# A change to a kernel

A Trainium2 kernel in raw Bass. Each change is traced through the code before it is run; then its result is given, and at the end why.

## The inputs

From the reference program:

~~~python
kernel_name = 'mk_flamingo_gated_d1_seqx_r2_41d4cf'
~~~

The reference program's inputs, by name, type and shape:

~~~text
x: float32 [4, 2048, 512]
ctx_1024: float32 [4, 77, 512]
mask_1x1xSxS2_ik0: int32 [1, 1, 2048, 77]
g_xattn: float32 [1]
g_ffn: float32 [1]
L0_xattn_wq: float32 [512, 512]
L0_xattn_bq: float32 [512]
L0_xattn_wk: float32 [512, 512]
L0_xattn_bk: float32 [512]
L0_xattn_wv: float32 [512, 512]
L0_xattn_bv: float32 [512]
L0_xattn_wo: float32 [512, 512]
L0_xattn_bo: float32 [512]
L0_ffn_clip_x: float32 [1]
L0_ffn_clip_down: float32 [1]
L0_ffn_w_gate: float32 [1408, 512]
L0_ffn_w_up: float32 [1408, 512]
L0_ffn_w_down: float32 [512, 1408]
~~~

## The kernel

This version passes the check below. Parts that the changes do not touch are left out, as marked.

~~~python
from contextlib import ExitStack
import numpy as np
import concourse.bass as bass
from concourse import mybir
from concourse.alu_op_type import AluOpType as ALU
f32 = mybir.dt.float32
f32r = mybir.dt.float32r
bf16 = mybir.dt.bfloat16
i8 = mybir.dt.int8
i32 = mybir.dt.int32
ACT = mybir.ActivationFunctionType
AX = mybir.AxisListType
B, S, D = 4, 2048, 512
KEYS = 77
H, DK = 16, 32
I = 1408
P = 128
TOK = 4 * P
CH = B * S // TOK
CB = S // TOK
DB = D // P
IB = I // P
HG = P // DK
G = H // HG
GK = HG * KEYS
HK = H * KEYS
ROWS = -(-GK // 3)
CUTS = [(r * ROWS, min(ROWS, GK - r * ROWS)) for r in range(3)]
NT = 3 * G
VP = -(-ROWS // 16) * 16
EPS = 1e-5
QMAX = 127.0
MASKED = -float(2 ** 60)
STEP = 256
STEPS = B * S // STEP
def wait(eng, sem, value):
    if not (isinstance(value, int) and value <= 0):
        eng.wait_ge(sem, value)
def wait_apart(eng, met_sem, met_value, sem, value):
    eng.wait_ge(met_sem, met_value)
    eng.wait_ge(sem, value)
def at_index(ap, axis, index):
    where = [slice(None)] * len(ap.shape)
    where[axis] = index if isinstance(index, int) else bass.ds(index, 1)
    got = ap[tuple(where)]
    return got if isinstance(index, int) else got.squeeze(axis)
def build(nc, x, ctx, mask, g_xattn, g_ffn, wq, bq, wk, bk, wv, bv, wo, bo, clip_x, clip_down,
          w_gate, w_up, w_down, out):
    stack = ExitStack()
    with stack:
        def sem(name):
            return stack.enter_context(nc.semaphore(name))
        size = {f32: 4, f32r: 4, i32: 4, bf16: 2, i8: 1}
        base = -(-nc.sbuf_base // 64) * 64
        def place(at, *tensors):
            made = []
            for name, shape, dt in tensors:
                made.append(nc.alloc_sbuf_tensor_at(name, shape, dt, offset=at))
                at += -(-int(np.prod(shape[1:])) * size[dt] // 32) * 32
            return [*made, at]
        (ident, identb, bq_sb, gates, wsc, sd, stat2, rstd2, gm, gmr, scl, hmax,
         newt, ve2, wam, small_end) = place(
            base,
            ("ident", [P, P], f32), ("identb", [P, P], bf16),
            ("bq_sb", [P, DB], f32),
            ("gates", [P, 4], f32),
            ("wsc", [P, 2, IB], f32),
            ("sd", [P, DB], f32),
            ("stat2", [P, 3, CH * 4], f32),
            ("rstd2", [P, CH * 4], f32),
            ("gm", [P, 2], f32), ("gmr", [P, 2], f32), ("scl", [P, 8], f32),
            ("hmax", [P, CH, 6], f32),
            ("newt", [P, 2, CH * 4], f32), ("ve2", [P, CH * 4], f32),
            ("wam", [P, 3, 2], f32))
        w_at = small_end
        W_T, Wd_T, w_end = place(w_at, ("W_T", [P, 2, DB, I], bf16), ("Wd_T", [P, IB, D], bf16))
        (raw, wi8, wbf, WqT_hi, WqT_lo, WoT_hi, WoT_lo, Kbd, Vbd, at) = place(
            w_end,
            ("raw", [P, I], f32), ("wi8", [P, I], i8), ("wbf", [P, I], bf16),
            ("WqT_hi", [P, DB, D], f32r), ("WqT_lo", [P, DB, D], f32r),
            ("WoT_hi", [P, DB, D], f32r), ("WoT_lo", [P, DB, D], f32r),
            ("Kbd", [P, 2, G, GK], f32r),
            ("Vbd", [VP, NT, P], f32))
        xnT_at = at
        xnT_hi, xnT_lo, at = place(at, ("xnT_hi", [P, DB, TOK], f32r), ("xnT_lo", [P, DB, TOK], f32r))
        oT_hi, oT_lo, _ = place(xnT_at, ("oT_hi", [P, DB, TOK], f32r), ("oT_lo", [P, DB, TOK], f32r))
        qT_at = at
        qT_hi, qT_lo, at = place(at, ("qT_hi", [P, DB, TOK], f32r), ("qT_lo", [P, DB, TOK], f32r))
        PT_at = at
        PT, at = place(at, ("PT", [ROWS, NT, TOK], f32))
        Pr_at = at
        Pr, at = place(at, ("Pr", [P, 4, HK], f32))
        xn_at = at
        (xn, xs, maskb, bo_sb, dscr, st1, mv1, ve1, y1, t1, r1, st2, mv2, mx, rs, ri, at) = place(
            at, ("xn", [P, 4, D], f32), ("xs", [P, 3, 4, D], f32), ("maskb", [P, S // P, KEYS], bf16),
            ("bo_sb", [P, D], f32), ("dscr", [P, D], f32),
            ("st1", [P, 4, 6], f32), ("mv1", [P, 4, 2], f32), ("ve1", [P, 4], f32), ("y1", [P, 4], f32),
            ("t1", [P, 4], f32), ("r1", [P, 4], f32), ("st2", [P, 4, 6], f32), ("mv2", [P, 3, 4], f32),
            ("mx", [P, 2, 8], f32), ("rs", [P, 2, H], f32), ("ri", [P, 2, H], f32))
        Kimg, _ = place(w_at, ("Kimg", [P, B, 2, G, GK], f32r))
        swk, swv, swq, _ = place(PT_at, ("swk", [P, DB, D], f32), ("swv", [P, DB, D], f32),
                                 ("swq", [P, DB, D], f32))
        Vimg, _ = place(PT_at, ("Vimg", [VP, B, NT, P], f32))
        swo, sctx, bk_sb, _ = place(Pr_at, ("swo", [P, DB, D], f32), ("sctx", [KEYS, B, D], f32),
                                    ("bk_sb", [P, DB], f32))
        WkT, WvT, _ = place(qT_at, ("WkT", [P, DB, D], f32), ("WvT", [P, DB, D], f32))
        ctxT, v_sb, bv_sb, _ = place(xnT_at, ("ctxT", [P, DB, B * KEYS], f32),
                                     ("v_sb", [KEYS, B, D], f32), ("bv_sb", [KEYS, D], f32))
        mask_i, _ = place(xn_at, ("mask_i", [P, S // P, KEYS], i32))
        xq_i8, xq, xqT, sil, hs, x2, at1 = place(
            w_end, ("xq_i8", [P, 4, D], i8), ("xq", [P, 4, D], bf16), ("xqT", [P, 2, DB, TOK], bf16),
            ("sil", [P, 2, TOK], f32), ("hs", [P, IB, TOK], f32), ("x2", [P, CH * 4, D], f32))
        hl, hi8, _ = place(w_end, ("hl", [P, 3, IB, STEP], f32), ("hi8", [P, 2, IB, STEP], i8))
        hq, y, sdrow, ones, _ = place(w_at, ("hq", [P, 2, IB, STEP], bf16), ("y", [P, 2, 2, D], f32),
                                      ("sdrow", [P, D], f32), ("ones", [P, P], f32))
        sdiag, _ = place(w_at + 2 * 2 * IB * STEP, ("sdiag", [P, D], f32))
        work = stack.enter_context(nc.psum_tensor("work", [P, 4, 512], f32))
        score = stack.enter_context(nc.psum_tensor("score", [P, 4, 512], f32))
        kimg_dram = nc.dram_tensor("kimg_dram", [P, B, 2 * G * GK], f32, kind="Internal").ap()
        vimg_dram = nc.dram_tensor("vimg_dram", [VP, B, NT * P], f32, kind="Internal").ap()
        x2_dram = nc.dram_tensor("x2_dram", [CH, P, 4, D], f32, kind="Internal").ap()
        h_dram = nc.dram_tensor("h_dram", [STEPS, P, IB, STEP], f32, kind="Internal").ap()
        x_in = x.rearrange("b s d -> (b s) d").rearrange("(c p j) d -> c p j d", p=P, j=4)
        x_out = out.rearrange("b s d -> (b s) d").rearrange("(c p j) d -> c p j d", p=P, j=4)
        wk_in, wv_in, wq_in, wo_in, ctx_in = map(sem, ("wk_in", "wv_in", "wq_in", "wo_in", "ctx_in"))
        small_in, mask_in, const_made, zero_made = map(sem, ("small_in", "mask_in", "const_made", "zero_made"))
        set_mm, set_hi, set_ev, gates_made = map(sem, ("set_mm", "set_hi", "set_ev", "gates_made"))
        kimg_out, vpiece, vimg_out, maskb_made, vzero = map(
            sem, ("kimg_out", "vpiece", "vimg_out", "maskb_made", "vzero"))
        x_loaded, k_loaded, v_loaded, x2_stored = map(sem, ("x_loaded", "k_loaded", "v_loaded", "x2_stored"))
        ln1_bn0, ln1_bn, ln1_step, ln1_log, ln1_pow, xn_made = map(
            sem, ("ln1_bn0", "ln1_bn", "ln1_step", "ln1_log", "ln1_pow", "xn_made"))
        xt_mm, xt_hi, xt_lo = map(sem, ("xt_mm", "xt_hi", "xt_lo"))
        q_mm, q_hi, q_lo = map(sem, ("q_mm", "q_hi", "q_lo"))
        s_mm, s_max, s_sub, exp_made, sum_made, ri_made, p_made = map(
            sem, ("s_mm", "s_max", "s_sub", "exp_made", "sum_made", "ri_made", "p_made"))
        pt_mm, pt_ev, o_mm, o_hi, o_lo = map(sem, ("pt_mm", "pt_ev", "o_mm", "o_hi", "o_lo"))
        y_mm, x_biased, x2_made = map(sem, ("y_mm", "x_biased", "x2_made"))
        ln2_bn, ln2_agg, ln2_dev, ln2_max, ln2_kept = map(
            sem, ("ln2_bn", "ln2_agg", "ln2_dev", "ln2_max", "ln2_kept"))
        raw_in, w_step, w_read, w_int, w_mm, w_ev = map(
            sem, ("raw_in", "w_step", "w_read", "w_int", "w_mm", "w_ev"))
        b1_step, b1_log, b1_pow, b1_red, xq_scaled = map(
            sem, ("b1_step", "b1_log", "b1_pow", "b1_red", "xq_scaled"))
        x2_in, xq_step, xq_made, xqt_mm, xqt_ev = map(
            sem, ("x2_in", "xq_step", "xq_made", "xqt_mm", "xqt_ev"))
        gu_mm, sil_made, h_made, h_max, f_end = map(sem, ("gu_mm", "sil_made", "h_made", "h_max", "f_end"))
        h_stored = [sem(f"h_stored{n}") for n in range(3)]
        b2_step, b2_red, sd_mm, sdrow_made = map(sem, ("b2_step", "b2_red", "sd_mm", "sdrow_made"))
        h_in = [sem(f"h_in{n}") for n in range(2)]
        hi8_made, hq_made, d_mm, y_scaled, y_made = map(
            sem, ("hi8_made", "hq_made", "d_mm", "y_scaled", "y_made"))
        y_out = [sem(f"y_out{n}") for n in range(2)]
        block = stack.enter_context(nc.Block())
        def slot(c, n):
            return c % n
        def tiles_of(t, n):
            return slice(t, t + n) if isinstance(t, int) else bass.ds(t, n)
        def heads(ap):
            return ap.rearrange("p g (h k) -> p g h k", k=KEYS)
        def pieces():
            for j in range(HG):
                for r, (lo, w) in enumerate(CUTS):
                    a, b = max(lo, j * KEYS), min(lo + w, (j + 1) * KEYS)
                    if a < b:
                        yield j, r, a - j * KEYS, b - j * KEYS, a - lo, b - lo
        LN1 = 9
        WS = 6
        GROUPS = [(0, 4), (4, 8), (8, IB)]
        PAIRS = -(-IB // 2)
        @block.sync
        def _(sp):
            def load_x(c):
                sp.dma_start(at_index(xs, 1, slot(c, 3)), at_index(x_in, 0, c)).then_inc(x_loaded, 16)
            def batch_of(c):
                return c // CB
            def load_k(c):
                sp.dma_start(Kbd[:].rearrange("p a g k -> p (a g k)").bitcast(f32),
                             at_index(kimg_dram, 1, batch_of(c))).then_inc(k_loaded, 16)
            def load_v(c):
                sp.dma_start(Vbd[:].rearrange("p t d -> p (t d)"),
                             at_index(vimg_dram, 1, batch_of(c))).then_inc(v_loaded, 16)
            def load_gate_up(i):
                for k, w in enumerate((w_gate, w_up)):
                    rows = at_index(w.rearrange("(i p) d -> i p d", p=P), 0, i)
                    sp.dma_start(raw[:, k * D:(k + 1) * D], rows).then_inc(raw_in, 16)
            def load_down(d):
                rows = at_index(w_down.rearrange("(d p) i -> d p i", p=P), 0, d)
                for k in range(2):
                    half = slice(k * I // 2, (k + 1) * I // 2)
                    sp.dma_start(raw[:, half], rows[:, half]).then_inc(raw_in, 16)
            def by_block(w):
                return w.rearrange("(m p) k -> p m k", p=P)
# ... lines 194 to 196 left out
            sp.dma_start(swq[:], by_block(wq)).then_inc(wq_in, 16)
            with nc.allow_non_contiguous_dma(reason="biases of 512 features, one to a partition"):
                sp.dma_start(bq_sb[:], bq.rearrange("(m p) -> p m", p=P)).then_inc(small_in, 16)
                sp.dma_start(bk_sb[:], bk.rearrange("(m p) -> p m", p=P)).then_inc(small_in, 16)
# ... lines 201 to 234 left out
            def store_x2(c):
                sp.wait_ge(x2_made, 4 * (c + 1))
                sp.wait_ge(ln2_dev, 4 * (c + 1))
                sp.dma_start(at_index(x2_dram, 0, c), at_index(xs, 1, slot(c + 3, 3))).then_inc(x2_stored, 16)
            def turn(c, load_raw=None, next_keys=True, next_x=True):
                sp.wait_ge(o_mm, 4 * c)
                load_v(c)
# ... lines 242 to 245 left out
                    sp.wait_ge(s_mm, 8 * (c + 1))
                    load_k(c + 1)
                store_x2(c - 1)
                if next_x:
                    sp.wait_ge(x2_stored, 16 * c)
                    load_x(c + 2)
            with sp.Fori(1, IB) as c:
                turn(c, lambda: load_gate_up(c))
            with sp.Fori(IB, CH - 2) as c:
                turn(c, lambda: load_down(c - IB))
            turn(CH - 2, lambda: load_down(DB - 1), next_x=False)
            turn(CH - 1, next_keys=False, next_x=False)
            sp.wait_ge(x2_stored, 16 * (CH - 1))
            store_x2(CH - 1)
            sp.wait_ge(x2_stored, 16 * CH)
            sp.wait_ge(ln2_kept, CH)
            def load_x2(c):
                sp.dma_start(x2[:, tiles_of(4 * c, 4), :], at_index(x2_dram, 0, c)).then_inc(x2_in, 16)
            def store_h(c):
                for n, (a, b) in enumerate(GROUPS):
                    sp.wait_ge(h_made, IB * c + b)
                    for s in range(2):
                        sp.dma_start(at_index(h_dram, 0, 2 * c + s)[:, a:b, :],
                                     hs[:, a:b, s * STEP:(s + 1) * STEP]).then_inc(h_stored[n], 16)
            load_x2(0)
            sp.wait_ge(x2_in, 16)
            load_x2(1)
            with sp.Fori(0, CH - 2) as c:
                sp.wait_ge(x2_in, 16 * (c + 2))
                load_x2(c + 2)
                store_h(c)
            for c in (CH - 2, CH - 1):
                store_h(c)
            def load_h(q, half):
                sp.dma_start(at_index(hl, 1, slot(q, 3)), at_index(h_dram, 0, q)).then_inc(h_in[half], 16)
            def store_y(q, half):
                sp.wait_ge(y_made, q + 1)
                sp.dma_start(at_index(x_out, 0, q // 2)[:, 2 * half:2 * half + 2, :],
                             y[:, half]).then_inc(y_out[half], 16)
            for n in range(3):
                sp.wait_ge(h_stored[n], 32 * CH)
            sp.wait_ge(h_max, PAIRS * CH)
            for q in range(2):
                load_h(q, q)
            with sp.Fori(0, STEPS // 2 - 1) as n:
                q0 = 2 * n
                for half in range(2):
                    q = q0 + half
                    sp.wait_ge(h_in[half], 8 * q0 + 16)
                    if half:
                        sp.wait_ge(hi8_made, q0 + half)
                    else:
                        sp.wait_ge(hi8_made, q0)
                    load_h(q + 2, half)
                    store_y(q, half)
            for half in range(2):
                store_y(STEPS - 2 + half, half)
            for half in range(2):
                sp.wait_ge(y_out[half], 16 * STEPS // 2)
        @block.gpsimd
        def _(pool):
            nc.gpsimd.memset(ident[:], 0.0).then_inc(zero_made, 1)
            nc.gpsimd.memset(identb[:], 0.0).then_inc(zero_made, 1)
            pool.wait_ge(zero_made, 2)
            for eye in (ident, identb):
                nc.gpsimd.affine_select(out=eye[:], in_=eye[:], compare_op=ALU.not_equal, fill=1.0, base=0,
                                        pattern=[[-1, P]], channel_multiplier=1).then_inc(const_made, 1)
            nc.gpsimd.memset(Kimg[:].rearrange("p b a g k -> p (b a g k)").bitcast(i32), 0).then_inc(zero_made, 1)
            pool.wait_ge(set_mm, 16)
            nc.gpsimd.memset(Vimg[:].rearrange("p b t d -> p (b t d)"), 0.0).then_inc(vzero, 1)
            pool.wait_ge(gates_made, 3)
            with pool.Fori(0, CH) as c:
                pool.wait_ge(xn_made, 4 * c + 4)
                xc = at_index(xs, 1, slot(c, 3))
                nc.gpsimd.tensor_tensor(xc, xc, bo_sb[:].unsqueeze(1).to_broadcast([P, 4, D]),
                                        ALU.add).then_inc(x_biased, 1)
                for j in range(4):
                    pool.wait_ge(ri_made, 4 * c + j + 1)
                    pr = Pr[:, j, :].rearrange("p (h k) -> p h k", k=KEYS)
                    nc.gpsimd.tensor_tensor(pr, pr, ri[:, j % 2, :].unsqueeze(2).to_broadcast([P, H, KEYS]),
                                            ALU.mult).then_inc(p_made, 1)
            pool.wait_ge(b1_step, 6)
            nc.gpsimd.partition_all_reduce(gmr[:, 0:1], gm[:, 0:1], P, bass.bass_isa.ReduceOp.max).then_inc(b1_red, 1)
            pool.wait_ge(b2_step, 1)
            nc.gpsimd.partition_all_reduce(gmr[:, 1:2], gm[:, 1:2], P, bass.bass_isa.ReduceOp.max).then_inc(b2_red, 1)
            with pool.Fori(0, STEPS // 2) as n:
                q0 = 2 * n
                for half in range(2):
                    pool.wait_ge(y_scaled, 2 * q0 + 2 * half + 2)
                    nc.gpsimd.tensor_tensor(y[:, half], y[:, half], x2[:, bass.ds(2 * q0 + 2 * half, 2), :],
                                            ALU.add).then_inc(y_made, 1)
        @block.tensor
        def _(pe):
            def three(psum, a_hi, a_lo, b_hi, b_lo, first, last):
                nc.tensor.matmul(psum, a_hi, b_hi, start=first, stop=False)
                nc.tensor.matmul(psum, a_hi, b_lo, start=False, stop=False)
                return nc.tensor.matmul(psum, a_lo, b_hi, start=False, stop=last)
            use = [0]
            def take():
                n = use[0]
                use[0] += 1
                wait(pe, set_ev, n - 3)
                return work[:, n % 4, :]
            def transposed(src, rows, blocks):
                for kb in range(DB):
                    psum = take()
                    for m in range(blocks):
                        last = nc.tensor.transpose(psum[:, m * rows:(m + 1) * rows],
                                                   src[:, m, kb * P:(kb + 1) * P], ident[:rows, :rows])
                    last.then_inc(set_mm, 1)
# ... lines 356 to 380 left out
            def transpose_x(c):
                pe.wait_ge(xn_made, 4 * c + 4)
                for kb in range(DB):
                    if not (isinstance(c, int) and c == 0):
                        pe.wait_ge(q_lo, 4 * c - 3 + kb)
                    wait(pe, x2_made, 4 * c - 7 + kb)
                    for j in range(4):
                        last = nc.tensor.transpose(work[:, kb, j * P:(j + 1) * P],
                                                   xn[:, j, kb * P:(kb + 1) * P], ident[:])
                    last.then_inc(xt_mm, 1)
            def queries(c):
                pe.wait_ge(xt_lo, 4 * c + 4)
                for m in range(DB):
                    for kb in range(DB):
                        ms = slice(m * P, (m + 1) * P)
                        last = three(work[:, m, :], WqT_hi[:, kb, ms], WqT_lo[:, kb, ms],
                                     xnT_hi[:, kb, :], xnT_lo[:, kb, :], kb == 0, kb == DB - 1)
                    last.then_inc(q_mm, 1)
            def transpose_p(c, after_queries=True):
                pe.wait_ge(p_made, 4 * c + 4)
                for n in range(NT):
                    if n >= 4:
                        pe.wait_ge(pt_ev, NT * c + n - 3)
                    elif after_queries:
                        pe.wait_ge(q_lo, 4 * c + 5 + n)
                    else:
                        pe.wait_ge(x2_made, 4 * c + n + 1 - 4)
                    lo, w = CUTS[n % 3]
# ... lines 409 to 413 left out
            def weights(block_no, blocks):
                pe.wait_ge(w_int, block_no + 1)
                pe.wait_ge(pt_ev, NT * (block_no + 1))
                for n in range(blocks):
                    into = work[:, 3 - n // 8, :].bitcast(bf16)
                    last = nc.tensor.transpose(into[:, (n % 8) * P:(n % 8 + 1) * P],
                                               wbf[:, n * P:(n + 1) * P], identb[:])
                last.then_inc(w_mm, 1)
            def scores(c, half):
                j, hh = half // 2, half % 2
                if half == 0:
                    pe.wait_ge(q_lo, 4 * c + 4)
                    pe.wait_ge(k_loaded, 16 * c + 16)
                wait(pe, s_sub, 8 * c + half - 1)
                for b in range(2):
                    g = 2 * hh + b
# ... lines 430 to 436 left out
            def values(c, g, weight_blocks=None):
                if g == 0:
                    pe.wait_ge(v_loaded, 16 * c + 16)
                pe.wait_ge(pt_ev, NT * c + 9 + g)
                if weight_blocks is not None and g >= 2:
                    pe.wait_ge(w_ev, weight_blocks)
                for r, (lo, w) in enumerate(CUTS):
                    last = nc.tensor.matmul(work[:, g, :], Vbd[:w, 3 * g + r, :], PT[:w, 3 * g + r, :],
                                            start=(r == 0), stop=(r == 2))
                last.then_inc(o_mm, 1)
            def project(c, j):
                if j == 0:
                    pe.wait_ge(o_lo, 4 * c + 4)
                for kb in range(DB):
                    js = slice(j * P, (j + 1) * P)
                    last = three(work[:, j, :], oT_hi[:, kb, js], oT_lo[:, kb, js],
                                 WoT_hi[:, kb, :], WoT_lo[:, kb, :], kb == 0, kb == DB - 1)
                last.then_inc(y_mm, 1)
# ... lines 455 to 484 left out
            def transpose_xq(c):
                pe.wait_ge(xq_made, c + 1)
                for n in range(2):
                    wait(pe, xqt_ev, 2 * c - 1 + n)
                    into = score[:, 2 + n, :].bitcast(bf16)
                    for kk in range(2):
                        for j in range(4):
                            kb = 2 * n + kk
                            last = nc.tensor.transpose(into[:, kk * TOK + j * P:kk * TOK + (j + 1) * P],
                                                       xq[:, j, kb * P:(kb + 1) * P], identb[:])
                    last.then_inc(xqt_mm, 1)
            def pair_of(it):
                n = 2 * (it % 3)
                return [work[:, n, :], work[:, n + 1, :]] if n < 4 else [score[:, 0, :], score[:, 1, :]]
            def gate_up(c, half, it):
                if it == 0:
                    pe.wait_ge(xqt_ev, 2 * c + 2)
                wait(pe, h_made, IB * c + (it - 2 if it >= 3 else (-1, 0, -2)[it]))
                for k, psum in enumerate(pair_of(it)):
                    for kb in range(DB):
                        last = nc.tensor.matmul(psum, W_T[:, k, kb, it * P:(it + 1) * P], xqT[:, half, kb, :],
                                                start=(kb == 0), stop=(kb == DB - 1))
                last.then_inc(gu_mm, 1)
            def chunk(c, half, more=True):
                for it in range(IB):
                    gate_up(c, half, it)
                    if it == 6 and more:
                        transpose_xq(c + 1)
# ... lines 513 to 525 left out
            pe.wait_ge(h_made, IB * CH)
            nc.tensor.matmul(score[:, 3, :], ones[:], sdiag[:], start=True, stop=True).then_inc(sd_mm, 1)
            def down(q, half):
                pe.wait_ge(hq_made, q + 1)
                for s in range(2):
                    wait(pe, y_scaled, 2 * q + s - 3)
                    for it in range(IB):
                        last = nc.tensor.matmul(work[:, 2 * half + s, :], hq[:, half, it, s * P:(s + 1) * P],
                                                Wd_T[:, it, :], start=(it == 0), stop=(it == IB - 1))
                    last.then_inc(d_mm, 1)
# ... lines 536 to 542 left out
        def _(act):
            nc_a = nc.scalar
            act.wait_ge(small_in, 128)
            nc_a.activation(gates[:, 2:4], gates[:, 2:4], ACT.Sigmoid).then_inc(gates_made, 1)
            nc_a.activation(gates[:, 0:2], gates[:, 0:2], ACT.Tanh).then_inc(gates_made, 1)
            for kb in range(DB):
                act.wait_ge(set_mm, 13 + kb)
                nc_a.activation(WqT_hi[:, kb, :], work[:, kb, :], ACT.Copy).then_inc(set_hi, 1)
            act.wait_ge(zero_made, 3)
            for m in range(DB):
                act.wait_ge(set_mm, 17 + m)
                for j in range(HG):
                    rows = slice(j * DK, (j + 1) * DK)
                    last = nc_a.activation(
                        Kimg[rows, :, 0, m, j * KEYS:(j + 1) * KEYS],
                        work[rows, m, :B * KEYS].rearrange("p (b k) -> p b k", k=KEYS),
                        ACT.Identity, bias=bk_sb[rows, m:m + 1])
                last.then_inc(set_hi, 1)
            for kb in range(DB):
                act.wait_ge(set_mm, 25 + kb)
                nc_a.activation(WoT_hi[:, kb, :], work[:, kb, :], ACT.Copy).then_inc(set_hi, 1)
            def rsqrt1(c):
                act.wait_ge(ln1_step, LN1 * c + 5)
                nc_a.activation(y1[:], ve1[:], ACT.Ln).then_inc(ln1_log, 1)
                act.wait_ge(ln1_log, c + 1)
                nc_a.activation(y1[:], y1[:], ACT.Exp, scale=-0.5).then_inc(ln1_pow, 1)
            def x_high(c):
                for kb in range(DB):
                    act.wait_ge(xt_mm, 4 * c + kb + 1)
                    if kb == 0:
                        act.wait_ge(vpiece, 16 * B * len(list(pieces())))
                    nc_a.activation(xnT_hi[:, kb, :], work[:, kb, :], ACT.Copy).then_inc(xt_hi, 1)
            def q_high(c):
                for m in range(DB):
                    act.wait_ge(q_mm, 4 * c + m + 1)
                    nc_a.activation(qT_hi[:, m, :], work[:, m, :], ACT.Identity,
                                    bias=bq_sb[:, m:m + 1]).then_inc(q_hi, 1)
            def p_out(c, a, b):
                for n in range(a, b):
                    act.wait_ge(pt_mm, NT * c + n + 1)
                    w = CUTS[n % 3][1]
                    nc_a.activation(PT[:w, n, :], work[:w, n % 4, :], ACT.Copy).then_inc(pt_ev, 1)
            def exps(c, j):
                act.wait_ge(s_sub, 8 * c + 2 * j + 2)
                nc_a.activation(Pr[:, j, :], Pr[:, j, :], ACT.Exp, scale=DK ** -0.5).then_inc(exp_made, 1)
            def o_high(c, g):
                act.wait_ge(o_mm, 4 * c + g + 1)
                nc_a.activation(oT_hi[:, g, :], work[:, g, :], ACT.Copy).then_inc(o_hi, 1)
            def gate_up_out(i):
                act.wait_ge(w_mm, i + 1)
                into = W_T[:, :, :, i * P:(i + 1) * P] if isinstance(i, int) else W_T[:, :, :, bass.ds(i * P, P)]
                nc_a.activation(into.rearrange("p a b k -> p (a b) k"),
                                work[:, 3, :].bitcast(bf16).rearrange("p (a k) -> p a k", k=P),
                                ACT.Copy).then_inc(w_ev, 1)
            def down_out(d):
                act.wait_ge(w_mm, IB + 1 + d)
                into = Wd_T[:, :, d * P:(d + 1) * P] if isinstance(d, int) else Wd_T[:, :, bass.ds(d * P, P)]
                nc_a.activation(into[:, 0:8, :], work[:, 3, :].bitcast(bf16).rearrange("p (a k) -> p a k", k=P),
                                ACT.Copy)
                nc_a.activation(into[:, 8:IB, :],
                                work[:, 2, :].bitcast(bf16)[:, :(IB - 8) * P].rearrange("p (a k) -> p a k", k=P),
                                ACT.Copy).then_inc(w_ev, 1)
            def turn(c, weights_out, next_norm=True):
                x_high(c)
                q_high(c)
# ... lines 608 to 626 left out
            act.wait_ge(vimg_out, 16)
            with act.Fori(1, IB + 1) as c:
                turn(c, lambda: gate_up_out(c - 1))
            with act.Fori(IB + 1, CH - 1) as c:
                turn(c, lambda: down_out(c - IB - 1))
            turn(CH - 1, lambda: down_out(DB - 1), next_norm=False)
            p_out(CH - 1, 0, NT)
            for g in range(G):
                o_high(CH - 1, g)
            act.wait_ge(b1_step, 1)
            nc_a.activation(rstd2[:], ve2[:], ACT.Ln).then_inc(b1_log, 1)
            act.wait_ge(b1_log, 1)
            nc_a.activation(rstd2[:], rstd2[:], ACT.Exp, scale=-0.5).then_inc(b1_pow, 1)
            def xq_out(c, half):
                for n in range(2):
                    act.wait_ge(xqt_mm, 2 * c + n + 1)
                    if n == 0:
                        wait(act, gu_mm, IB * (c - 1))
                    nc_a.activation(xqT[:, half, 2 * n:2 * n + 2, :].rearrange("p a k -> p (a k)"),
                                    score[:, 2 + n, :].bitcast(bf16), ACT.Copy).then_inc(xqt_ev, 1)
            def silu(c, it):
                gate = pair[it % 3][0]
                act.wait_ge(gu_mm, IB * c + it + 1)
                wait(act, h_made, IB * c + (it - 1 if it >= 2 else 0))
                nc_a.activation(sil[:, it % 2, :], gate, ACT.Silu, scale=wsc[:, 0, it:it + 1]).then_inc(sil_made, 1)
            pair = [[work[:, 0, :]], [work[:, 2, :]], [score[:, 0, :]]]
            def chunk(c, half, more=True):
                for it in range(IB):
                    silu(c, it)
                    if it == 7 and more:
                        xq_out(c + 1, 1 - half)
            xq_out(0, 0)
            act.wait_ge(xq_scaled, 1)
            chunk(0, 0)
            chunk(1, 1)
            with act.Fori(1, CH // 2 - 1) as n:
                c0 = 2 * n
                chunk(c0, 0)
                chunk(c0 + 1, 1)
            chunk(CH - 2, 0)
            chunk(CH - 1, 1, more=False)
            def quantise(q, half, parity_count):
                act.wait_ge(h_in[half], parity_count)
                wait(act, hq_made, q - 1)
                nc_a.activation(hi8[:, half].rearrange("p a t -> p (a t)"),
                                at_index(hl, 1, slot(q, 3)).rearrange("p a t -> p (a t)"),
                                ACT.Copy, scale=scl[:, 3:4]).then_inc(hi8_made, 1)
            act.wait_ge(b2_step, 8)
            quantise(0, 0, 16)
            quantise(1, 1, 16)
            with act.Fori(1, STEPS // 2) as n:
                q0 = 2 * n
                for half in range(2):
                    quantise(q0 + half, half, 8 * q0 + 16)
        @block.vector
        def _(dve):
            v = nc.vector
            def plain(n, out, psum):
                dve.wait_ge(set_mm, n + 1)
                v.tensor_copy(out, psum).then_inc(set_ev, 1)
            for kb in range(DB):
                plain(kb, WkT[:, kb, :], work[:, kb, :])
            for kb in range(DB):
                plain(4 + kb, ctxT[:, kb, :], work[:, kb, :B * KEYS])
            for kb in range(DB):
                plain(8 + kb, WvT[:, kb, :], work[:, kb, :])
            for kb in range(DB):
                dve.wait_ge(set_hi, kb + 1)
                v.tensor_tensor(WqT_lo[:, kb, :], work[:, kb, :], WqT_hi[:, kb, :].bitcast(f32),
                                ALU.subtract).then_inc(set_ev, 1)
            for m in range(DB):
                dve.wait_ge(set_hi, 5 + m)
                for j in range(HG):
                    rows = slice(j * DK, (j + 1) * DK)
                    cols = slice(j * KEYS, (j + 1) * KEYS)
                    last = v.scalar_tensor_tensor(
                        Kimg[rows, :, 1, m, cols],
                        work[rows, m, :B * KEYS].rearrange("p (b k) -> p b k", k=KEYS),
                        bk_sb[rows, m:m + 1], Kimg[rows, :, 0, m, cols].bitcast(f32), ALU.add, ALU.subtract)
                last.then_inc(set_ev, 1)
            for b in range(B):
                dve.wait_ge(set_mm, 21 + b)
                v.tensor_tensor(v_sb[:, b, :], work[:KEYS, b, :], bv_sb[:], ALU.add).then_inc(set_ev, 1)
            for kb in range(DB):
                dve.wait_ge(set_hi, 9 + kb)
                v.tensor_tensor(WoT_lo[:, kb, :], work[:, kb, :], WoT_hi[:, kb, :].bitcast(f32),
                                ALU.subtract).then_inc(set_ev, 1)
# ... lines 714 to 718 left out
            def newton(y_, ve_, t_, out_, step, count):
                v.tensor_tensor(t_, y_, y_, ALU.mult).then_inc(step, 1)
                dve.wait_ge(step, count + 1)
                v.tensor_tensor(t_, t_, ve_, ALU.mult).then_inc(step, 1)
                dve.wait_ge(step, count + 2)
                v.tensor_scalar(t_, t_, -0.5, 1.5, ALU.mult, ALU.add).then_inc(step, 1)
                dve.wait_ge(step, count + 3)
                v.tensor_tensor(out_, y_, t_, ALU.mult).then_inc(step, 1)
                dve.wait_ge(step, count + 4)
            def norm1_stats(last):
                c = last + 1
                xc = at_index(xs, 1, slot(c, 3))
                first = isinstance(c, int) and c == 0
                for j in range(4):
                    v.bn_stats(st1[:, j, :], xc[:, j, :]).then_inc(ln1_bn0 if first else ln1_bn, 1)
                if first:
                    dve.wait_ge(ln1_bn0, 4)
                else:
                    wait_apart(dve, set_ev, 28, ln1_bn, 4 * last + 4)
                for j in range(4):
# ... lines 739 to 741 left out
            def norm1(c):
                dve.wait_ge(ln1_pow, c + 1)
                newton(y1[:], ve1[:], t1[:], r1[:], ln1_step, LN1 * c + 5)
                wait(dve, xt_mm, 4 * c)
                xc = at_index(xs, 1, slot(c, 3))
                for j in range(4):
                    v.tensor_scalar(xn[:, j, :], xc[:, j, :], mv1[:, j, 0:1], r1[:, j:j + 1],
                                    ALU.subtract, ALU.mult).then_inc(xn_made, 1)
            def x_low(c):
                for kb in range(DB):
                    dve.wait_ge(xt_hi, 4 * c + kb + 1)
                    v.tensor_tensor(xnT_lo[:, kb, :], work[:, kb, :], xnT_hi[:, kb, :].bitcast(f32),
                                    ALU.subtract).then_inc(xt_lo, 1)
            def q_low(c, next_norm=True):
                for m in range(DB):
                    dve.wait_ge(q_hi, 4 * c + m + 1)
                    if m == DB - 1 and next_norm:
                        dve.wait_ge(x_loaded, 16 * c + 32)
                        dve.wait_ge(xn_made, 4 * c + 4)
                    v.scalar_tensor_tensor(qT_lo[:, m, :], work[:, m, :], bq_sb[:, m:m + 1],
                                           qT_hi[:, m, :].bitcast(f32), ALU.add, ALU.subtract).then_inc(q_lo, 1)
            def softmax(c, half):
                j, hh, n = half // 2, half % 2, half % 2
                dve.wait_ge(s_mm, 8 * c + half + 1)
                wait(dve, s_sub, 8 * c + half - 1)
                src = heads(score[:, 2 * n:2 * n + 2, :GK])
                m8 = mx[:, n, :].rearrange("p (g h) -> p g h", g=2)
                v.tensor_reduce(m8, src, AX.X, ALU.max).then_inc(s_max, 1)
                dve.wait_ge(s_max, 8 * c + half + 1)
                if half == 0:
                    wait(dve, pt_mm, NT * c)
                    dve.wait_ge(set_mm, 28)
                dst = Pr[:, j, hh * 2 * GK:(hh + 1) * 2 * GK].rearrange("p (g h k) -> p g h k", g=2, k=KEYS)
                v.tensor_tensor(dst, src, m8.unsqueeze(3).to_broadcast([P, 2, HG, KEYS]),
                                ALU.subtract).then_inc(s_sub, 1)
            def sums(c, j):
                dve.wait_ge(exp_made, 4 * c + j + 1)
                wait(dve, p_made, 4 * c + j - 1)
                v.tensor_reduce(rs[:, j % 2, :], Pr[:, j, :].rearrange("p (h k) -> p h k", k=KEYS),
                                AX.X, ALU.add).then_inc(sum_made, 1)
                dve.wait_ge(sum_made, 4 * c + j + 1)
                v.reciprocal(ri[:, j % 2, :], rs[:, j % 2, :]).then_inc(ri_made, 1)
            def o_low(c, g):
                dve.wait_ge(o_hi, 4 * c + g + 1)
                v.tensor_tensor(oT_lo[:, g, :], work[:, g, :], oT_hi[:, g, :].bitcast(f32),
                                ALU.subtract).then_inc(o_lo, 1)
            def residual(c, j):
                dve.wait_ge(y_mm, 4 * c + j + 1)
                dve.wait_ge(x_biased, c + 1)
                if j == 0:
                    wait(dve, ln2_kept, c)
                xt = at_index(xs, 1, slot(c + 3, 3))[:, j, :]
                v.scalar_tensor_tensor(xt, work[:, j, :], gates[:, 0:1], xt, ALU.mult, ALU.add).then_inc(x2_made, 1)
                count = 4 * c + j + 1
# ... lines 796 to 799 left out
                dve.wait_ge(ln2_agg, count)
                wait(dve, ln2_max, count - 1)
                v.tensor_scalar(dscr[:], xt, mv2[:, 0, j:j + 1], None, ALU.subtract).then_inc(ln2_dev, 1)
                dve.wait_ge(ln2_dev, count)
                v.tensor_reduce(mv2[:, 2, j:j + 1], dscr[:], AX.X, ALU.max,
                                apply_absolute_value=True).then_inc(ln2_max, 1)
                if j == 3:
                    dve.wait_ge(ln2_max, count)
                    v.tensor_copy(stat2[:, :, tiles_of(4 * c, 4)], mv2[:]).then_inc(ln2_kept, 1)
            def quantise_weights(block_no, parts, per_part, scale_to):
                n = WS * block_no
                dve.wait_ge(raw_in, 32 * block_no + 32)
                wait(dve, w_int, block_no)
                whole = raw[:, :parts * per_part].rearrange("p (a k) -> p a k", a=parts)
                v.tensor_reduce(wam[:, 0, :parts], whole, AX.X, ALU.max, apply_absolute_value=True).then_inc(w_step, 1)
                dve.wait_ge(w_step, n + 1)
                v.tensor_scalar(wam[:, 1, :parts], wam[:, 0, :parts], 1.0 / QMAX, None, ALU.mult).then_inc(w_step, 1)
# ... lines 817 to 825 left out
                dve.wait_ge(w_step, n + 6)
                wait(dve, w_mm, block_no)
                v.tensor_copy(wbf[:, :2 * cut], wi8[:, :2 * cut]).then_inc(w_int, 1)
            def gate_up_weights(i):
                to = wsc[:, :, i] if isinstance(i, int) else wsc[:, :, bass.ds(i, 1)].squeeze(2)
                quantise_weights(i, 2, D, to)
            def down_weights(d):
                to = sd[:, tiles_of(d, 1)]
                quantise_weights(IB + d, 1, I, to)
            def turn(c, weights_in, next_norm=True):
                x_low(c)
                q_low(c, next_norm)
# ... lines 838 to 897 left out
            dve.wait_ge(b1_red, 1)
            v.tensor_scalar(scl[:, 0:1], gmr[:, 0:1], gates[:, 2:3], 1.0 / QMAX, ALU.mult, ALU.mult).then_inc(b1_step, 1)
            dve.wait_ge(b1_step, 7)
            v.reciprocal(scl[:, 1:2], scl[:, 0:1]).then_inc(b1_step, 1)
            dve.wait_ge(b1_step, 8)
            v.tensor_scalar(rstd2[:], rstd2[:], scl[:, 1:2], None, ALU.mult).then_inc(b1_step, 1)
            dve.wait_ge(w_step, WS * (CH - 1))
            v.tensor_scalar(wsc[:], wsc[:], scl[:, 0:1], None, ALU.mult).then_inc(xq_scaled, 1)
            dve.wait_ge(b1_step, 9)
            dve.wait_ge(xq_scaled, 1)
            def quantise_x(c):
                dve.wait_ge(x2_in, 16 * c + 16)
                wait(dve, xq_made, c)
                for j in range(4):
                    t = tiles_of(4 * c + j, 1)
                    xt = x2[:, t, :].rearrange("p a d -> p (a d)")
                    v.tensor_scalar(xq_i8[:, j, :], xt, stat2[:, 0, t], rstd2[:, t],
                                    ALU.subtract, ALU.mult).then_inc(xq_step, 1)
                dve.wait_ge(xq_step, 4 * c + 5)
                wait(dve, xqt_mm, 2 * c)
                v.tensor_copy(xq[:], xq_i8[:]).then_inc(xq_made, 1)
            ups = [work[:, 1, :], work[:, 3, :], score[:, 1, :]]
            def hidden(c, it):
                for n, (a, _) in enumerate(GROUPS):
                    if it == a:
                        wait(dve, h_stored[n], 32 * c)
                if it == 0:
                    wait(dve, h_max, PAIRS * c)
                dve.wait_ge(sil_made, IB * c + it + 1)
                v.scalar_tensor_tensor(hs[:, it, :], ups[it % 3], wsc[:, 1, it:it + 1], sil[:, it % 2, :],
                                       ALU.mult, ALU.mult).then_inc(h_made, 1)
                if it % 2 or it == IB - 1:
                    dve.wait_ge(h_made, IB * c + it + 1)
                    a = it // 2 * 2
                    v.tensor_reduce(at_index(hmax, 1, c)[:, it // 2:it // 2 + 1],
                                    hs[:, a:it + 1, :].rearrange("p a t -> p (a t)"), AX.X, ALU.max,
                                    apply_absolute_value=True).then_inc(h_max, 1)
            def chunk(c, more=True):
                for it in range(IB):
                    hidden(c, it)
                    if it == 2 and more:
                        quantise_x(c + 1)
# ... lines 940 to 951 left out
            dve.wait_ge(b2_red, 1)
            v.tensor_scalar(scl[:, 2:3], gmr[:, 1:2], gates[:, 3:4], None, ALU.mult).then_inc(b2_step, 1)
            dve.wait_ge(b2_step, 6)
            v.tensor_scalar(scl[:, 4:5], scl[:, 2:3], 1.0 / QMAX, None, ALU.mult).then_inc(b2_step, 1)
            dve.wait_ge(b2_step, 7)
            v.reciprocal(scl[:, 3:4], scl[:, 4:5]).then_inc(b2_step, 1)
            v.tensor_scalar(scl[:, 5:6], scl[:, 4:5], gates[:, 1:2], None, ALU.mult).then_inc(b2_step, 1)
            dve.wait_ge(b2_step, 9)
            dve.wait_ge(sd_mm, 1)
            v.tensor_scalar(sdrow[:], score[:, 3, :], scl[:, 5:6], None, ALU.mult).then_inc(sdrow_made, 1)
            dve.wait_ge(sdrow_made, 1)
            def cast(q, half):
                dve.wait_ge(hi8_made, q + 1)
                wait(dve, d_mm, 2 * (q - 1))
                v.tensor_copy(hq[:, half], hi8[:, half]).then_inc(hq_made, 1)
            def scale(q, half, parity_count):
                wait(dve, y_out[half], parity_count)
                for s in range(2):
                    dve.wait_ge(d_mm, 2 * q + s + 1)
                    v.tensor_tensor(y[:, half, s, :], work[:, 2 * half + s, :], sdrow[:],
                                    ALU.mult).then_inc(y_scaled, 1)
# ... lines 973 to 986 left out
_INS = ["x", "ctx_1024", "mask_1x1xSxS2_ik0", "g_xattn", "g_ffn", "L0_xattn_wq", "L0_xattn_bq",
        "L0_xattn_wk", "L0_xattn_bk", "L0_xattn_wv", "L0_xattn_bv", "L0_xattn_wo", "L0_xattn_bo",
        "L0_ffn_clip_x", "L0_ffn_clip_down", "L0_ffn_w_gate", "L0_ffn_w_up", "L0_ffn_w_down"]
def kernel(**inputs):
# ... lines 991 to 994 left out
    for name in _INS:
        a = np.ascontiguousarray(inputs[name])
        arrays[f"in_{name}"] = a
        args.append(nc.dram_tensor(f"in_{name}", a.shape, mybir.dt.from_np(a.dtype), kind="ExternalInput").ap())
    args.append(nc.dram_tensor("out_x", (B, S, D), f32, kind="ExternalOutput").ap())
# ... lines 1000 to 1003 left out
~~~

## The check

Each version is built for the chip and then run in the instruction-level simulator with its race detector on. The run must end, and the outputs must be finite and agree with the reference within bounds. A version can fail by a data race, a semaphore race, a deadlock, NaN or inf, wrong values, a read of memory that it has not written, or a refusal by the build. The simulator fills memory that was never written with NaN and refuses most reads of bytes that still belong to an earlier tile.

## Change 1, to the kernel above

~~~diff
--- before.py
+++ after.py
@@ -52,6 +52,7 @@
             return stack.enter_context(nc.semaphore(name))
         size = {f32: 4, f32r: 4, i32: 4, bf16: 2, i8: 1}
         base = -(-nc.sbuf_base // 64) * 64
+        USABLE = 229368
         def place(at, *tensors):
             made = []
             for name, shape, dt in tensors:
@@ -107,10 +108,11 @@
         ctxT, v_sb, bv_sb, _ = place(xnT_at, ("ctxT", [P, DB, B * KEYS], f32),
                                      ("v_sb", [KEYS, B, D], f32), ("bv_sb", [KEYS, D], f32))
         mask_i, _ = place(xn_at, ("mask_i", [P, S // P, KEYS], i32))
-        xq_i8, xq, xqT, sil, hs, x2, at1 = place(
+        xq_i8, xq, xqT, sil, hs, _ = place(
             w_end, ("xq_i8", [P, 4, D], i8), ("xq", [P, 4, D], bf16), ("xqT", [P, 2, DB, TOK], bf16),
-            ("sil", [P, 2, TOK], f32), ("hs", [P, IB, TOK], f32), ("x2", [P, CH * 4, D], f32))
-        hl, hi8, _ = place(w_end, ("hl", [P, 3, IB, STEP], f32), ("hi8", [P, 2, IB, STEP], i8))
+            ("sil", [P, 2, TOK], f32), ("hs", [P, IB, TOK], f32))
+        x2, _ = place((USABLE - CH * 4 * D * 4) // 64 * 64, ("x2", [P, CH * 4, D], f32))
+        hl, hi8, _ = place(w_end, ("hl", [P, 4, IB, STEP], f32), ("hi8", [P, 2, IB, STEP], i8))
         hq, y, sdrow, ones, _ = place(w_at, ("hq", [P, 2, IB, STEP], bf16), ("y", [P, 2, 2, D], f32),
                                       ("sdrow", [P, D], f32), ("ones", [P, P], f32))
         sdiag, _ = place(w_at + 2 * 2 * IB * STEP, ("sdiag", [P, D], f32))
@@ -147,7 +149,7 @@
         gu_mm, sil_made, h_made, h_max, f_end = map(sem, ("gu_mm", "sil_made", "h_made", "h_max", "f_end"))
         h_stored = [sem(f"h_stored{n}") for n in range(3)]
         b2_step, b2_red, sd_mm, sdrow_made = map(sem, ("b2_step", "b2_red", "sd_mm", "sdrow_made"))
-        h_in = [sem(f"h_in{n}") for n in range(2)]
+        h_in = [sem(f"h_in{n}") for n in range(4)]
         hi8_made, hq_made, d_mm, y_scaled, y_made = map(
             sem, ("hi8_made", "hq_made", "d_mm", "y_scaled", "y_made"))
         y_out = [sem(f"y_out{n}") for n in range(2)]
@@ -276,8 +278,8 @@
                 store_h(c)
             for c in (CH - 2, CH - 1):
                 store_h(c)
-            def load_h(q, half):
-                sp.dma_start(at_index(hl, 1, slot(q, 3)), at_index(h_dram, 0, q)).then_inc(h_in[half], 16)
+            def load_h(q, k):
+                sp.dma_start(hl[:, k], at_index(h_dram, 0, q)).then_inc(h_in[k], 16)
             def store_y(q, half):
                 sp.wait_ge(y_made, q + 1)
                 sp.dma_start(at_index(x_out, 0, q // 2)[:, 2 * half:2 * half + 2, :],
@@ -285,21 +287,18 @@
             for n in range(3):
                 sp.wait_ge(h_stored[n], 32 * CH)
             sp.wait_ge(h_max, PAIRS * CH)
-            for q in range(2):
+            for q in range(3):
                 load_h(q, q)
-            with sp.Fori(0, STEPS // 2 - 1) as n:
-                q0 = 2 * n
-                for half in range(2):
-                    q = q0 + half
-                    sp.wait_ge(h_in[half], 8 * q0 + 16)
-                    if half:
-                        sp.wait_ge(hi8_made, q0 + half)
-                    else:
-                        sp.wait_ge(hi8_made, q0)
-                    load_h(q + 2, half)
-                    store_y(q, half)
-            for half in range(2):
-                store_y(STEPS - 2 + half, half)
+            def four_steps(m, last=False):
+                for k in range(4):
+                    q = 4 * m + k
+                    if not (last and k):
+                        sp.wait_ge(hi8_made, q + 1)
+                        load_h(q + 3, (k + 3) % 4)
+                    store_y(q, k % 2)
+            with sp.Fori(0, STEPS // 4 - 1) as m:
+                four_steps(m)
+            four_steps(STEPS // 4 - 1, last=True)
             for half in range(2):
                 sp.wait_ge(y_out[half], 16 * STEPS // 2)
         @block.gpsimd
@@ -665,19 +664,18 @@
                 chunk(c0 + 1, 1)
             chunk(CH - 2, 0)
             chunk(CH - 1, 1, more=False)
-            def quantise(q, half, parity_count):
-                act.wait_ge(h_in[half], parity_count)
-                wait(act, hq_made, q - 1)
-                nc_a.activation(hi8[:, half].rearrange("p a t -> p (a t)"),
-                                at_index(hl, 1, slot(q, 3)).rearrange("p a t -> p (a t)"),
-                                ACT.Copy, scale=scl[:, 3:4]).then_inc(hi8_made, 1)
+            def four_steps(m):
+                for k in range(4):
+                    q = 4 * m + k
+                    act.wait_ge(h_in[k], 16 * m + 16)
+                    wait(act, hq_made, q - 1)
+                    nc_a.activation(hi8[:, k % 2].rearrange("p a t -> p (a t)"),
+                                    hl[:, k].rearrange("p a t -> p (a t)"),
+                                    ACT.Copy, scale=scl[:, 3:4]).then_inc(hi8_made, 1)
             act.wait_ge(b2_step, 8)
-            quantise(0, 0, 16)
-            quantise(1, 1, 16)
-            with act.Fori(1, STEPS // 2) as n:
-                q0 = 2 * n
-                for half in range(2):
-                    quantise(q0 + half, half, 8 * q0 + 16)
+            four_steps(0)
+            with act.Fori(1, STEPS // 4) as m:
+                four_steps(m)
         @block.vector
         def _(dve):
             v = nc.vector
~~~

### Trace

1. The diff, in order.
 - `USABLE = 229368` is a new byte constant.
 - The `place` at `w_end` now ends with `hs`. `x2` [128, 64, 512] f32 moves to `(USABLE - CH*4*D*4)//64*64`. `hl` goes from 3 to 4 slots, which also shifts `hi8`.
 - `h_in` goes from 2 to 4 semaphores.
 - SP: `load_h(q, k)` fills `hl[:, k]` and increments `h_in[k]`. Three loads are primed. `four_steps` replaces the loop of two steps.
 - ACT: `quantise` becomes `four_steps`, reading `hl[:, k]` and writing `hi8[:, k % 2]`.
 - PE, DVE and Pool lines are unchanged.

2. New names and operands. SP's `four_steps`, with `m` and `last`, and ACT's, with `m` alone, are local to their own blocks. `hl[:, k]` has a Python index, so it is [128, 11, 256] f32, which matches `at_index(h_dram, 0, q)`. The activation reads f32 in SBUF and writes i8 in SBUF, with the same kind of operands as before. STEPS = 32, so ACT runs m = 0, then 1..7. SP runs m = 0..6, then 7 with `last=True`. Shapes and names close.

3. Can a load overwrite an `hl` slot that is still being read? For q = 0, SP waits `hi8_made` ≥ 1 and loads h 3 into slot 3, a first use. For q = 1 it waits ≥ 2 and loads h 4 into slot 0, whose reader (q = 0) gave increment 1. In the middle, m = 3, k = 2, q = 14: the wait is 15 and h 17 goes to slot 1, last read by q = 13, increment 14. At the end, m = 7, k = 0, q = 28: the wait is 29 and h 31 goes to slot 3, last read by q = 27. For k = 1..3 of the last trip `not (last and k)` is false, so no step 32 is loaded. Loads number 3 + 28 + 1 = 32. Slot reuse is ordered by `sp.wait_ge(hi8_made, q + 1)`.

4. Can two DMAs blur one `h_in`? `h_in[k]` gets 16 per load, and ACT waits for `16 * m + 16`. The second load on `h_in[0]` (h 4) is issued after `hi8_made` ≥ 2, and ACT passed `h_in[0]` ≥ 16 before its first activation. Only one load per semaphore is ever in flight. The removed `sp.wait_ge(h_in[half], 8 * q0 + 16)` is therefore covered through ACT's own wait and `hi8_made`.

5. Is there a cycle between SP and the others? `store_y(0)` follows a wait for `hi8_made` ≥ 1. ACT's q = 0 and q = 1 need only primed loads, `hq_made` ≤ 0 and the `b2_step` ≥ 8 waited for before them. q = 2 needs `hq_made` ≥ 1, which DVE gives after `hi8_made` ≥ 1 and a `d_mm` wait of at most 0. SP at q = 2 waits `hi8_made` ≥ 3, which does not depend on `store_y(2)`. DVE's `scale` waits on `y_out` from stores two steps earlier, and those were issued already. No cycle appears in the printed lines.

6. Space: bytes before the weights. 512 + 256 + 32 + 32 + 96 + 32 + 768 + 256 + 32 + 32 + 32 + 384 + 512 + 256 + 32 = 3264. `W_T` is 22528 and `Wd_T` is 11264. So `w_end` = base + 37056.
 - `xq_i8`..`hs`: 2048 + 4096 + 8192 + 4096 + 22528 = 40960, ending at base + 78016.
 - New `hl`: 4 × 11264 = 45056, from base + 37056 to base + 82112.
 - `hi8`: 5632, from base + 82112 to base + 87744.
 - New `x2`: 229368 − 131072 = 98296, rounded down to 98240; it ends at 229312.
 - Before the change: `hl` + `hi8` were 39424, below `x2` at `w_end` + 40960.

7. Is `x2` clear of `hi8`? That needs base + 87744 ≤ 98240, so base ≤ 10496. The value of `nc.sbuf_base` is not printed, so it has to be bounded from the rest. The attention phase takes 58624 (`raw`..`Vbd`) + 16384 + 16384 + 24576 + 19712 + 8192 + 24576 + 2464 + 4096 + 736 = 175744 beyond `w_end`, so it ends at base + 212800. The Trainium skill's SBUF page gives 224 KiB = 229376 active, less 16 KiB for DMA descriptor scratch, about 212992 usable. The passing layout fills that to within 192 bytes.

8. Where is the scratch? The Trainium skill does not say. With it at the bottom, base is 16384 plus a little, the attention phase ends just under 229368, and `USABLE` is the true top. With it at the top, base is near 0 but the space would end near 212992, and `x2` ending at 229312 would lie in the scratch. The constant 229368 fits the first reading. A layout with a low base and a top of 229368 would need the scratch absent; the lines of `kernel` that could set this are left out.

9. Following base = 16384 (anything small added only worsens it): `hl` ends at 98496, so slot 3 covers the first 256 bytes of `x2` tile 0. `hi8[:, 0]` is 98496..101312, over tiles 0 and 1. `hi8[:, 1]` is 101312..104128, over tiles 1 (100288..102336) and 2 (102336..104384). So new memory is shared while `x2` is live: Pool reads `x2[:, bass.ds(2 * q0 + 2 * half, 2), :]`, tiles 0 and 1, for q = 0.

10. Are these accesses ordered? ACT's write of `hi8[:, 0]` for q = 0 precedes Pool's read through `hi8_made`, `hq_made`, `d_mm` and `y_scaled`; that leaves quantised bytes in place of the residual. ACT's write of `hi8[:, 1]` for q = 1 waits only for `h_in[1]` ≥ 16 and `hq_made` ≥ 0. Pool's read of tile 1 for q = 0 waits for `y_scaled` ≥ 2, which needs only `hi8_made` ≥ 1. Nothing orders that write with that read. Likewise `load_h(3, 3)` waits for `hi8_made` ≥ 1 and writes the first bytes of tile 0, with no wait on `y_made` before it. Both pairs are unordered accesses to the same SBUF bytes.

11. Does the move of `x2` hurt earlier phases? `load_x2(0)` follows `x2_stored` ≥ 16 * CH and `ln2_kept` ≥ CH, when the attention buffers are finished by the printed chain. `hs` ends at 94400 with this base, below 98240. The hidden-layer phase is clean. Primed loads follow `h_stored` and `h_max`, so `hl` over `xq`, `sil` and `hs` closes too.

12. Weighing. The slot rotation and semaphores hold. The fault is space: `hl` plus `hi8` grew to 50688 bytes, while `x2` moved by less than the 9728 bytes needed if the base lies above the scratch. The unordered ACT write of `hi8[:, 1]` against Pool's first read of `x2`, and the slot 3 DMA, would be reported as a race before wrong outputs are compared. What remains open is the unseen base: a low one with the full top would pass, and a reserved top would be refused by the build or overlap the scratch. The forecast is a data race.

Verdict before the run: it fails with a data race (chance of passing: 23 in 100).

### Result

The version failed with a data race.

~~~text
RaceCondition: Single-core race (core 0)
READ(x2_118) without proper synchronization with prior op WRITE(hi8_120) which is Activation instruction #738, but this READ is only synchronized with Activation instructions through #737.
Prior Instruction I-3814 : ACT Activation wait:S[hq_made]>=1 out=[dt.int8@hi8_120_set:[[5632, 128], [1, 2816]]] in=[dt.float32@hl_119_set+5632:[[11264, 128], [1, 2816]], 0, dt.float32@scl_59_set+3:[[8, 128], [1, 1]], 0] func=ActivationFunctionType.Copy  update:S[hi8_made]++1
Current Instruction I-595 :  PL TensorTensor out=[dt.float32@y_122_set:[[2048, 128], [1, 1024]]] in=[dt.float32@y_122_set:[[2048, 128], [1, 1024]], dt.float32@x2_118_set:R[Pool_tmp_600][[32768, 128], [1, 1024]]] op=AluOpType.add  update:S[y_made]++1
~~~

## Trying a fix

Step 10 found this fault: ACT #738 writes `hi8` half 1 after `hq_made` >= 1, while Pool I-595 reads `x2`. Step 9's slot 3 overlap needs mending too. Moving `hi8` into consumed slots, and `hl` down into W_T's 512 spare bytes, clears both; `x2` has no room upward.

~~~diff
--- before.py
+++ after.py
@@ -75,5 +75,5 @@
             ("wam", [P, 3, 2], f32))
         w_at = small_end
-        W_T, Wd_T, w_end = place(w_at, ("W_T", [P, 2, DB, I], bf16), ("Wd_T", [P, IB, D], bf16))
+        Wd_T, W_T, w_end = place(w_at, ("Wd_T", [P, IB, D], bf16), ("W_T", [P, 2, DB, I], bf16))
         (raw, wi8, wbf, WqT_hi, WqT_lo, WoT_hi, WoT_lo, Kbd, Vbd, at) = place(
             w_end,
@@ -113,8 +113,10 @@
             ("sil", [P, 2, TOK], f32), ("hs", [P, IB, TOK], f32))
         x2, _ = place((USABLE - CH * 4 * D * 4) // 64 * 64, ("x2", [P, CH * 4, D], f32))
-        hl, hi8, _ = place(w_end, ("hl", [P, 4, IB, STEP], f32), ("hi8", [P, 2, IB, STEP], i8))
-        hq, y, sdrow, ones, _ = place(w_at, ("hq", [P, 2, IB, STEP], bf16), ("y", [P, 2, 2, D], f32),
-                                      ("sdrow", [P, D], f32), ("ones", [P, P], f32))
-        sdiag, _ = place(w_at + 2 * 2 * IB * STEP, ("sdiag", [P, D], f32))
+        late_at = w_at + 2 * IB * D
+        hq, y, sdrow, ones, hl_at = place(late_at, ("hq", [P, 2, IB, STEP], bf16), ("y", [P, 2, 2, D], f32),
+                                          ("sdrow", [P, D], f32), ("ones", [P, P], f32))
+        hl, _ = place(hl_at, ("hl", [P, 4, IB, STEP], f32))
+        hi8, _ = place(hl_at, ("hi8", [P, 4, 4 * IB, STEP], i8))
+        sdiag, _ = place(late_at + 2 * 2 * IB * STEP, ("sdiag", [P, D], f32))
         work = stack.enter_context(nc.psum_tensor("work", [P, 4, 512], f32))
         score = stack.enter_context(nc.psum_tensor("score", [P, 4, 512], f32))
@@ -294,5 +296,5 @@
                     q = 4 * m + k
                     if not (last and k):
-                        sp.wait_ge(hi8_made, q + 1)
+                        sp.wait_ge(hq_made, q + 1)
                         load_h(q + 3, (k + 3) % 4)
                     store_y(q, k % 2)
@@ -669,6 +671,6 @@
                     q = 4 * m + k
                     act.wait_ge(h_in[k], 16 * m + 16)
-                    wait(act, hq_made, q - 1)
-                    nc_a.activation(hi8[:, k % 2].rearrange("p a t -> p (a t)"),
+                    wait(act, hi8_made, q)
+                    nc_a.activation(hi8[:, (k + 3) % 4, :IB].rearrange("p a t -> p (a t)"),
                                     hl[:, k].rearrange("p a t -> p (a t)"),
                                     ACT.Copy, scale=scl[:, 3:4]).then_inc(hi8_made, 1)
@@ -962,5 +964,5 @@
                 dve.wait_ge(hi8_made, q + 1)
                 wait(dve, d_mm, 2 * (q - 1))
-                v.tensor_copy(hq[:, half], hi8[:, half]).then_inc(hq_made, 1)
+                v.tensor_copy(hq[:, half], at_index(hi8, 1, slot(q + 3, 4))[:, :IB]).then_inc(hq_made, 1)
             def scale(q, half, parity_count):
                 wait(dve, y_out[half], parity_count)
~~~

`hl` now ends at base + 81600, below `x2` at 98240 for any base up to 16640. Step q writes `hi8` into slot q - 1 after that slot's activation; the refill waits for cast q. No load waits on its own consumer, so no cycle appears. Risks are the `Wd_T`/`W_T` swap under `Kimg`, whose release is in left-out lines, and the dynamic slot in `cast`. Passing is likely. Chance of passing: 82 in 100.

The patched version passed the check.

The run confirms that the patched layout and waits pass together; it was not run on a chip. The patch cures the overlap and keeps four slots, but each refill now waits for the cast. The swap of `Wd_T` and `W_T` was not tested alone.

"writes `hi8` half 1" is false: the output has no offset, so it is half 0, and the source offset 5632 is slot 2. The slot 3 overlap needs base above 16128, so it is only likely.

## Why change 1 failed

The rule behind the message: a read and a write of the same bytes must be ordered one way or the other. Pool's `x2` read for q = 0 follows `y_scaled` ≥ 2, which does not need the activation of q = 2, and no wait made that activation follow `y_made`. The passing kernel was protected by `x2` following `hs` in one `place`, at `w_end` + 40960, while `hl` and `hi8` took 39424 bytes.

Given the overlap that the message shows, a chip would be harmed too: the q = 0 write of `hi8[:, 0]` precedes Pool's first `x2` read through the semaphore chain, so overlapped residual bytes are destroyed on any schedule (not run). This second fault has its own rule: bytes may be given to another tensor only if its first write to them is ordered after the last read of what they hold.

The trace in hindsight. Steps 9 and 10 decided it. Step 10 is false about the q = 1 write, and step 12 repeats it. The totals recount: 3264, 37056, 175744, and an end at base + 212800.

Step 10 named the q = 1 write and the slot 3 load; the message names the q = 2 write of `hi8[:, 0]`, the same overlap. Its "which needs only `hi8_made` ≥ 1" and "Nothing orders that write with that read" are false: the message says the READ is synchronised with Activation instructions through #737, and the q = 1 activation comes before #738, the q = 2 one. The order of `cast` and `scale` in the left-out DVE lines probably gives that ordering.

Step 8 guessed the base. The first run settles it partly: `hi8[:, 0]` ended at base + 84928 and met `x2` at 98240, so base exceeds 13312. In the patched version `hl` and `hi8` share bytes that end at base + 81600. If base is at most 16640, as the guessed base of 16384 is, the overwritten residuals and any slot 3 overlap are gone too.

To carry over. When a buffer placed by hand gains a slot or a neighbour of it is moved, add up the end of every tensor in that `place` against each live tensor above it, and list who still reads that one, even if the slot rotation itself is sound.
